# A change to a kernel

A Trainium2 kernel in raw Bass. Each change is traced through the code before it is run; then its result is given, and at the end why.

## The inputs

From the reference program:

~~~python
kernel_name = 'mk_gnn_resnorm_d1_gnn_r16_bf87d7'
_drawn_inputs = setup_inputs
def setup_inputs(seed: int=0):
    np.random.seed(seed)
    _w = jnp.asarray
    def _rec_inputs():
        import jax
        import jax.numpy as jnp
        _gk = jax.random.key(seed)
        x = 0.0002542 + 0.9999 * jax.random.normal(jax.random.fold_in(_gk, 1), (6250, 128), jnp.float32)
        src = jax.random.randint(jax.random.fold_in(_gk, 2), (100000,), 0, 6250, jnp.int32)
        dst = jnp.minimum((6250 * jax.random.uniform(jax.random.fold_in(_gk, 3), (100000,)) ** 2.0).astype(jnp.int32), 99999)
        _o = jnp.argsort(dst, stable=True)
        src = src[_o]
        dst = dst[_o]
        edge_type_4 = jax.random.randint(jax.random.fold_in(_gk, 12), (100000,), 0, 4, jnp.int32)
        return (x, src, dst, edge_type_4)
    x, src, dst, edge_type_4 = _rec_inputs()
    def _L0_gnn_setup():
        import jax, jax.numpy as jnp
        import numpy as np
        N_NODES = 6250
        N_EDGES = 40000
        D = 128
        N_REL = 4
        N_LAYERS = 3
        def _rgcn_conv(x, edge_index, edge_type, W, root, bias):
            src, dst = (edge_index[0], edge_index[1])
            x_src = x[src]
            out = x @ root + bias
            for r in range(N_REL):
                mask = (edge_type == r).astype(x.dtype)
                s = jax.ops.segment_sum(x_src * mask[:, None], dst, num_segments=N_NODES)
                c = jax.ops.segment_sum(mask, dst, num_segments=N_NODES)
                mean = s / jnp.maximum(c, 1.0)[:, None]
                out = out + mean @ W[r]
            return out
        key = jax.random.key(seed)
        k = jax.random.split(key, 6)
        edge_index = jax.random.randint(k[0], (2, N_EDGES), 0, N_NODES, dtype=jnp.int32)
        edge_type = jax.random.randint(k[1], (N_EDGES,), 0, N_REL, dtype=jnp.int32)
        x_init = jax.random.normal(k[2], (N_NODES, D), dtype=jnp.float32)
        scale = 1.0 / np.sqrt(D)
        weights = jax.random.normal(k[3], (N_LAYERS, N_REL, D, D), dtype=jnp.float32) * scale
        roots = jax.random.normal(k[4], (N_LAYERS, D, D), dtype=jnp.float32) * scale
        biases = jax.random.normal(k[5], (N_LAYERS, D), dtype=jnp.float32) * 0.01
        return {'edge_index': edge_index, 'edge_type': edge_type, 'x_init': x_init, 'weights': weights, 'roots': roots, 'biases': biases}
    _L0_gnn_all = _L0_gnn_setup()
    _L0_gnn_in = {k: v for k, v in _L0_gnn_all.items() if k in ('weights', 'roots', 'biases')}
    del _L0_gnn_all
    return {'x': x, 'src': src, 'dst': dst, 'edge_type_4': edge_type_4, 'L0_gnn_weights': _L0_gnn_in['weights'], 'L0_gnn_roots': _L0_gnn_in['roots'], 'L0_gnn_biases': _L0_gnn_in['biases']}
def setup_inputs(seed=0):
    import zlib
    import numpy as np
    out = dict(_drawn_inputs(seed))
    spreads = {}
    factors = {'L0_gnn_biases': 7.639}
    for name, (base, spread) in spreads.items():
        noise = np.random.default_rng([zlib.crc32(name.encode()), seed]).standard_normal(out[name].shape)
        drawn = base * np.exp(spread * noise) if base else spread * noise
        out[name] = jnp.asarray(drawn.astype(out[name].dtype))
    for name, factor in factors.items():
        out[name] = (out[name] * factor).astype(out[name].dtype)
    return out
~~~

## The kernel

This version passes the check below. Parts that the changes do not touch are left out, as marked.

~~~python
import math
import numpy as np
import concourse.bass as bass
import concourse.mybir as mybir
from contextlib import ExitStack
F32 = mybir.dt.float32
I32 = mybir.dt.int32
U8 = mybir.dt.uint8
BF16 = mybir.dt.bfloat16
F16 = mybir.dt.float16
F32R = mybir.dt.float32r
ALU = mybir.AluOpType
ACT = mybir.ActivationFunctionType
AX = mybir.AxisListType
P = 128
D = 128
NR = 4
NL = 3
RW = 1024
FAR = 1000000
EPS = 1e-5
# ... lines 22 to 28 stand in the diff
GATHER = 1.36, 1.25
LAST = 10
class Plan:
    def __init__(self, N, E):
        self.N, self.E = N, E
        self.NP = NP = -(-E // RW)
        self.NG = NG = -(-E // 512)
        self.NT = -(-E // P)
        self.NB = NB = -(-N // P)
        node = lambda g: N * (g / NG) ** 2
        self.need = [max(0, int((node(g) - 96) // P)) for g in range(2 * NP)]
        self.win = []
# ... lines 41 to 53 left out
        self.TH = 4 * g
        self.D = min(DENSE, len(self.win))
        self.NK = -(-N // BUCKET)
        self.parts = [NB if w < self.D else self.NK for w in range(len(self.win))]
# ... lines 58 to 64 left out
        self.NSL, self.WB = n, m
        self.quads = [list(range(a, min(a + 4, self.NK))) for a in range(0, self.NK, 4)]
        self.duos = [list(range(a, min(a + 2, self.NK))) for a in range(0, self.NK, 2)]
# ... lines 68 to 73 stand in the diff
            last = self.win[w - 1][0]
            k = min(NB, max(int(node(last) + 40) // P + 2, int(node(g) + 40) // P + 1))
# ... lines 76 to 81 left out
        self.phases, cur = [], []
# ... lines 83 to 94 left out
        self.span = [4 * (self.win[p[-1]][1] - self.win[p[0]][0]) for p in self.phases]
# ... lines 96 to 100 left out
def constants(N, E):
    pl = Plan(N, E)
    e = np.arange(P, dtype=np.float32)
    return {
# ... lines 105 to 108 left out
        "c_need": (P * np.array(pl.need, np.float32)).reshape(pl.NP, 2),
        "c_most": pl.most.reshape(pl.NP, 2),
        "c_odd": np.tile(odd_rows(P, np.float32), (P, 1)),
# ... lines 112 to 118 stand in the diff
    layers = []
    def cost(li, it):
        if it[0] == "X":
# ... lines 122 to 132 left out
        if it[0] in "BD":
# ... lines 134 to 136 left out
    for li in range(NL):
        W, KH, sparse = pl.W[li], pl.KH[li], pl.sparse[li]
        NS = len(sparse)
# ... lines 140 to 144 left out
        arrive, eaten, items = [], [], []
# ... lines 146 to 196 left out
        pace = max(1.0, (pool + sum(ntile) * gather - start - ENDING) / sum(max(cost(li, it)) for it in dense))
        due = start
        done, late = KH, list(range(KH))
# ... lines 200 to 205 stand in the diff
                flush()
            items.append(it)
# ... lines 208 to 217 left out
        def step_pool():
            nonlocal pool
            n = len(arrive)
            if n >= NS:
# ... lines 222 to 228 stand in the diff
            arrive.append(pool + land)
            return True
        while True:
# ... lines 232 to 242 left out
            free = batch or len(batches) < 2
            m = added[0] if n == NS and not dense else max(c for t, c in log if t <= pe - (SPREAD if NS - n > LAST else SPREAD / 4))
            full = pl.NB if m == NS else min(pl.need[sparse[m - 1]], pl.NB) if m > 1 else 0
            nx = dense[0] if dense else None
            x_done = not any(it[0] == "X" for it in dense)
            over = n == NS and not dense
# ... lines 249 to 268 left out
                pe += 0.9
            elif li == NL - 1 and late and added[1] == W and full >= KH:
# ... lines 271 to 277 stand in the diff
                else:
                    items.append(nx)
                if nx[0] == "F" and nx[1] + 1 < min(W, pl.D) and not pl.second[li][nx[1]] and not pl.second[li][nx[1] + 1]:
                    due = max(due, pe + (TURN if li else TURN / 2))
                p, d, a = cost(li, nx)
                due = max(due + pace * max(p, d, a), pe - BEHIND)
# ... lines 284 to 302 left out
def rgcn_kernel(nc, x, src, dst, typ, weights, roots, biases, c_ident, c_iota, c_tri, c_col, c_need,
                c_most, c_odd, c_odd16, c_irep, out):
    N, E = x.shape[0], src.shape[0]
    pl = Plan(N, E)
    NP, NG, NT, NB, NSL, TH = pl.NP, pl.NG, pl.NT, pl.NB, pl.NSL, pl.TH
# ... lines 308 to 310 left out
    R = 9
    NS = 6
# ... lines 313 to 316 left out
    AS = 3
# ... lines 318 to 320 left out
    NPB = 2
# ... lines 322 to 324 left out
    W = len(pl.win)
    NCH, NPC = len(pl.chunks), len(pl.pieces)
    NX = -(-NB // 4)
# ... lines 328 to 334 left out
    width = [c * k for (_, _, c), k in zip(pl.win, pl.parts)]
    DN, NKB, NQD, ND = pl.D, pl.NK, len(pl.quads), len(pl.duos)
# ... lines 337 to 343 stand in the diff
    ta = tv = ny = 0
    for b in range(NX):
# ... lines 346 to 351 left out
    for li, items in enumerate(layers):
        for n, it in enumerate(items):
# ... lines 354 to 360 stand in the diff
                ends_at.append(acc_total)
            elif it[0] == "C" and it[1] in pl.built[li]:
# ... lines 363 to 384 left out
                lasts.append(it[1])
    def added(li, pos):
# ... lines 387 to 394 stand in the diff
            if it[0] == "E":
                y_no[li + 1, it[1]] = len(y_no)
    piece_no, chunk_no = {}, {}
    for li, items in enumerate(layers):
        for it in items:
# ... lines 400 to 408 left out
    for li, it in ((li, it) for li, items in enumerate(layers) for it in items):
# ... lines 410 to 423 left out
    with ctx:
        sb = lambda name, shape, dt=F32: ctx.enter_context(nc.sbuf_tensor(name, shape, dt))
        ps = lambda name, shape: ctx.enter_context(nc.psum_tensor(name, shape, F32))
        sem = lambda name: ctx.enter_context(nc.semaphore(name))
# ... lines 428 to 438 left out
        for n, (li, g) in enumerate(sgroups):
# ... lines 440 to 443 left out
        ident, iota = sb("ident", [P, P]), sb("iota", [P, P])
# ... lines 445 to 447 left out
        run3 = lambda z: z.rearrange("p (a c) -> p a c", a=3)
        odd_f, odd_h = sb("odd_f", [P, P + 4]), sb("odd_h", [P, NR * P + 4], F16)
        odd128f, odd512 = rows3(odd_f[:], P), rows3(odd_h[:], NR * P)
# ... lines 451 to 465 left out
        idxc = sb("idxc", [P, NT4], I32)
        relc, wc = sb("relc", [P, NT4]), sb("wc", [P, NT4])
# ... lines 468 to 471 left out
        wt = sb("wt", [P, NL, NR, D])
        rt = sb("rt", [P, NL, D])
        bt = sb("bt", [P, NL])
        ring = sb("ring", [P, R * 512])
        S = sb("S", [P, NS, 4, P + 2])
        flat = lambda a, b: S[:, a:b].rearrange("p s i c -> p (s i c)")
# ... lines 478 to 484 left out
        assert W - DN <= 3 * NR
        def weights_of(w):
# ... lines 487 to 492 stand in the diff
        PBW = 8 * P + 12 * max(width)
        V = sb("V", [P, max(NR * P + OH + NPB * PBW // 2, 4 * WB + 4 * TH + 4 * (NP + 2) + TH // 2)])
        cap, tot, offs, adj = (V[:, i * WB:(i + 1) * WB] for i in range(4))
        blk, tmpi, tmp2 = (V[:, 4 * WB + i * TH:4 * WB + (i + 1) * TH].bitcast(I32) for i in range(3))
        relw = V[:, 4 * WB + 3 * TH:4 * WB + 4 * TH]
# ... lines 498 to 503 stand in the diff
        pb = V[:, NR * P + OH:NR * P + OH + NPB * PBW // 2].bitcast(F16).rearrange("p (v c) -> p v c", v=NPB)
# ... lines 505 to 513 left out
        zx = yst[:, :, 0:NR * D].rearrange("p s (j f) -> p s j f", f=D)
        scn = pl.SCN
# ... lines 516 to 523 stand in the diff
        row = lambda i, dt=F32: U[0:NP, i * RX:i * RX + RW].bitcast(dt)
        a_src, a_typ, a_idx, a_dstf, a_rel = row(0, I32), row(1, I32), row(3), row(4), row(5)
        a_dstx = U[0:NP, 2 * RX:3 * RX].bitcast(I32)
# ... lines 527 to 535 left out
        rep_of = lambda i: brep[:, 0:pl.span[i] * pl.parts[pl.phases[i][0]]].rearrange("p (b t) -> p b t", t=pl.span[i])
        xs = sb("xs", [P, 2, NB, D], F32R)
        with nc.sbuf_tensor("afull", [P, AF, PIECE, NR * P], F32R) as afull:
# ... lines 539 to 542 left out
        over = 2 * 2 * 4 * P + 2 * 4 * D + 6 * (NR * P + 2)
        if over < AF * PIECE * NR * P:
# ... lines 545 to 551 stand in the diff
        psG, psR = psGR[:, 0:P], psRB[:, 0:P]
        part = [psGR, psRB]
        psY = [ps("psY0", [P, 512]), ps("psY1", [P, 512])]
# ... lines 555 to 570 stand in the diff
        s_si = [sem(f"s_si{i}") for i in range(NS)]
        s_z = [sem(f"s_z{i}") for i in range(NZ)]
        s_xs = [sem(f"s_xs{i}") for i in range(YS)]
# ... lines 574 to 602 left out
        def y_stored(e, li):
            for s in range(YS):
                e.wait_ge(s_yd[s], sum(store_inc(n) for n in range(s, (li + 1) * NB, YS)))
# ... lines 606 to 617 left out
        def sync_engine(e):
# ... lines 619 to 629 left out
            e.dma_start(iota[:], c_iota).then_inc(q["s_k0"], 16)
# ... lines 631 to 643 left out
            assert n2 == N_E2
            for t, c in ((need_t, c_need), (most_t, c_most), (dumpc, c_col)):
# ... lines 646 to 654 stand in the diff
        def z_plan():
            total = [0] * NZ
            for b, ks in enumerate(lasts):
                parts = len(z_moves(ks))
# ... lines 659 to 663 left out
        def z_parts(ks):
            full = [k for k in ks if bw[k] == P]
            parts = [(0, len(full), P)] if full else []
# ... lines 667 to 676 left out
        def sp_fast(e):
            last_piece = {cc: piece_no[li, ("C", w, min(2 * k + 1, NPC - 1))] for (li, w, k), cc in chunk_no.items()}
            def load_chunk(li, w, k):
                cc = chunk_no[li, w, k]
                if cc >= AS:
                    e.wait_ge(q["s_cv"], last_piece[cc - AS] + 1)
                    e.wait_ge(s_as[cc % AS], 16 * (cc // AS))
                e.dma_start(aring[:, cc % AS, 0:len(pl.chunks[k]), :], a_view(w, k)).then_inc(s_as[cc % AS], 16)
# ... lines 685 to 695 left out
            for li, items in enumerate(layers):
                order = [(w, k) for w in range(min(pl.W[li], DN)) if w not in pl.built[li] for k in range(NCH)]
                if li:
                    before = chunk_no[li, 0, 0]
                    for s in range(AS):
                        e.wait_ge(s_as[s], 16 * len(range(s, before, AS)))
# ... lines 702 to 728 left out
                def weights_out(n):
                    g = sgroups[n][1]
                    e.wait_ge(q["s_S"], n + 1)
# ... lines 732 to 738 stand in the diff
                    e.wait_ge(q["s_pe"], n - NS + 1)
                    e.dma_start(S[:, n % NS, :, 0:P], s_dram[g].rearrange("p (i c) -> p i c", c=P)).then_inc(s_si[n % NS], 16)
                for it in items:
# ... lines 742 to 769 left out
                    elif it[0] == "C":
# ... lines 771 to 773 left out
                        if w in pl.built[li] and piece_no[li, it] == last_piece[cc]:
                            e.wait_ge(q["s_cv"], last_piece[cc] + 1)
                            e.dma_start(a_view(w, k), aring[:, cc % AS, 0:len(pl.chunks[k]), :]).then_inc(s_as[cc % AS], 16)
# ... lines 777 to 788 left out
        def branch(e, name, fast):
            e.wait_ge(q["s_fl"], 1)
            v = e.value_load(flag_i[0:1, 0:1], min_val=0, max_val=8 * P)
            with e.If(v < 1):
# ... lines 793 to 801 stand in the diff
            if spare_of(n) is None:
                ring_total[place_of(n)] += 16 * len(tiles[g])
                ring_need[n] = ring_total[place_of(n)]
# ... lines 805 to 809 left out
        def rows_at(n, i, m):
            s = spare_of(n)
            if s is None:
                at = place_of(n) * 512 + i * P
                return ring[0:m, at:at + P]
            return xn[0:m, 4 * s + i, :]
# ... lines 816 to 822 stand in the diff
                                     bass.IndirectOffsetOnAxis(ap=idxc[0:m, t:t + 1], axis=0)
                                     ).then_inc(landed(n), 16)
        def gpsimd_engine(e):
# ... lines 826 to 829 left out
            if tail:
                last = e.memset(a_dstx[0:1, 0:1], -1)
# ... lines 832 to 838 stand in the diff
                gather(e, n)
            branch(e, "POOL", pool_fast)
# ... lines 841 to 849 left out
        def pe_block(e, li, k):
            n = y_no[li, k]
            h = B[:, P * k:P * k + bw[k]]
            if li == 0:
                e.wait_ge(q["s_tA"], k // 4 + 1)
# ... lines 855 to 862 left out
            if li:
                e.wait_ge(q["s_rev"], n)
                e.transpose(psY[1][0:bw[k], P:P + D], h, ident[:])
                e.matmul(psY[1][:, 0:bw[k]], rt[:, li, :], h, start=True, stop=True).then_inc(q["s_rm"], 1)
# ... lines 867 to 889 left out
        def pe_rank(e, i):
            w0, w1 = pl.phases[i][0], pl.phases[i][-1] + 1
            n = (w1 - w0) * pl.parts[w0]
            t = tot[:, pl.at[w0]:pl.at[w0] + n]
            e.wait_ge(q["s_tot"], i + 1)
            if i == 0:
                e.wait_ge(q["s_k0"], 80)
            bases = [(psGR[:, 400 + w:401 + w], onesf[0:1, :], dstc[0:1, 4 * g:4 * g + 1])
                     for w, g in enumerate(starts)] if i == 0 else []
            pe_small(e, *bases, (psGR[:, 0:n], upper, t), (psGR[:, 256:256 + n], onesf, t))
        def pe_places(e, i):
            w0, w1 = pl.phases[i][0], pl.phases[i][-1]
            n = 4 * (pl.win[w1][1] - pl.win[w0][0])
            e.wait_ge(q["s_prod"], i + 1)
            e.wait_ge(q["s_sm"], small[0])
            m = pl.parts[w0]
            for b in range(m):
                last = e.matmul(psGR[:, 0:n], ident16[:], sc[:, b * n:(b + 1) * n], start=(b == 0), stop=(b == m - 1))
            small[0] += 1
            last.then_inc(q["s_small"], 1)
        def tensor_engine(e):
            def xt(b):
# ... lines 912 to 918 left out
                if b >= 2:
                    e.wait_ge(q["s_tA"], b - 1)
# ... lines 921 to 927 left out
            NPH = len(pl.phases)
            for k in range(NB):
# ... lines 930 to 935 left out
                if k == min(2, NB - 1):
                    e.wait_ge(q["s_tev"], 1)
                    pe_cols(e, a_dstf, ("s_dst", 1))
                if k == min(4, NB - 1):
                    e.wait_ge(q["s_tev"], 2)
# ... lines 941 to 943 left out
                if k == min(37, NB - 1):
                    e.wait_ge(q["s_tev"], 3)
# ... lines 946 to 956 left out
            pe_roots(e)
            e.wait_ge(q["s_aw"], 1)
# ... lines 959 to 971 stand in the diff
            e.wait_ge(q["s_w1"], 32)
            e.wait_ge(q["s_rev"], NB)
            for li, items in enumerate(layers):
                for pos, it in enumerate(items):
                    if it[0] == "S":
                        n = sbase[li] + it[1]
                        g = sgroups[n][1]
                        if n in loads:
                            e.wait_ge(s_si[n % NS], loads[n])
# ... lines 981 to 988 left out
                        last.then_inc(q["s_pe"], 1)
# ... lines 990 to 1016 left out
        def pe_bins(e, w, g):
# ... lines 1018 to 1027 left out
            for i in range(4):
                t = 4 * g + i
                first, end = t == 4 * a, t == 4 * b - 1
# ... lines 1031 to 1088 left out
        def pe_pick(e, li, it):
# ... lines 1090 to 1101 left out
            last.then_inc(q["s_bg"], 1)
        def pe_sums(e, li, it):
# ... lines 1104 to 1107 left out
            e.wait_ge(q["s_gv"], n + 1)
            e.wait_ge(q["s_ok"], n + 1)
# ... lines 1110 to 1114 left out
            last.then_inc(q["s_bdn"], 1)
        def act_out(e, li, k):
# ... lines 1117 to 1120 left out
            if li and n % NB == 0:
                e.wait_ge(q["s_xw"], NX * li)
            e.activation(yst[0:bw[k], n % YS, 0:NR * D], y_bank(li, k)[0:bw[k], :], ACT.Copy).then_inc(q["s_yev"], 1)
            if li:
                e.wait_ge(q["s_rm"], n + 1)
                e.activation(yst[0:bw[k], n % YS, NR * D:(NR + 1) * D], psY[1][0:bw[k], P:P + D], ACT.Copy)
                e.activation(B[:, P * k:P * k + bw[k]], psY[1][:, 0:bw[k]], ACT.Identity,
                             bias=bt[:, li:li + 1]).then_inc(q["s_rev"], 1)
        layouts = [(pl.span[i], pl.parts[p[0]]) for i, p in enumerate(pl.phases)]
        fresh = [i for i in range(2, len(layouts)) if layouts[i] != layouts[i - 1]]
        def slot_free(e, n):
            if n > 1:
                last = [v for (l, w, k), v in duo_no.items() if quad_no[l, w, k // 2] == n - 2][-1]
                e.wait_ge(q["s_bg"], last + 1)
        def scalar_engine(e):
            e.dma_start(ident[:], c_ident).then_inc(q["s_c"], 16)
            e.dma_start(xn[:, 0:nxt0, :], x[0:nxt0 * P, :].rearrange("(k p) f -> p k f", p=P)).then_inc(q["s_x0"], 16)
            e.dma_start(wt[:, 0], weights[0].rearrange("r i o -> i r o")).then_inc(q["s_w0"], 16)
            e.dma_start(rt[:, 0], roots[0]).then_inc(q["s_w0"], 16)
# ... lines 1140 to 1143 left out
            def cp(b):
                e.wait_ge(q["s_st"], b + 1)
                n = min(4 * P, N - 4 * P * b)
                e.activation(B[:, 4 * P * b:4 * P * b + n], psT[b % 2][:, 0:n], ACT.Copy).then_inc(q["s_tA"], 1)
# ... lines 1148 to 1153 left out
            for b in range(NX):
                n = min(4 * P, N - 4 * P * b)
# ... lines 1156 to 1170 stand in the diff
                w = [w for w, (a, b, _) in enumerate(pl.win) if a <= g < b][0]
                n, v = width[w], g % NPB
                e.wait_ge(q["s_pc"], g + 1)
                if g >= NPB:
                    e.wait_ge(q["s_pu"], g - NPB + 1)
# ... lines 1176 to 1179 left out
            def apart(li, it):
                n, m = quad_no[li, it[1], it[2]], len(pl.quads[it[2]])
                e.wait_ge(q["s_bt"], n + 1)
# ... lines 1183 to 1185 left out
                last.then_inc(q["s_oz"], 1)
                e.wait_ge(q["s_oz"], made[li, it[1], it[2]][1])
                e.activation(oT[:, n % 2, 0:2, 0:m * P], oT[:, n % 2, 0:2, 0:m * P], ACT.Relu, bias=dumpc[:, 6:7], scale=-1.0
                             ).then_inc(q["s_oa"], 1)
            values(0)
            lb, spread = 0, None
            for li, items in enumerate(layers):
                order = [it for it in items if it[0] == "C"]
                turned = set()
                def turn(it):
# ... lines 1196 to 1200 left out
                    if n == cbase[li] and dbase[li]:
                        e.wait_ge(q["s_bdn"], dbase[li])
                    e.wait_ge(s_as[cc % AS], 16 * (cc // AS + 1))
                    e.wait_ge(q["s_dn"], n - AF + 1)
                    e.activation(afull[:, n % AF, 0:m, :], aring[:, cc % AS, o:o + m, :], ACT.Copy).then_inc(q["s_cv"], 1)
                def handle(it):
# ... lines 1207 to 1209 left out
                    else:
                        m = len(it[1])
                        e.wait_ge(q["s_sq"], lb + 1)
                        e.activation(sd[:, 0:m], mv[:, 0:m, 1], ACT.Sqrt, bias=epst[:, 0:1]).then_inc(q["s_sd"], 1)
                        lb += 1
                held, widened = None, 0
                for pos, it in enumerate(items):
# ... lines 1217 to 1228 left out
                    elif it[0] == "B":
                        n, m = duo_no[li, it[1], it[2]], len(pl.duos[it[2]])
                        e.wait_ge(q["s_bg"], n + 1)
                        if n > 1:
                            e.wait_ge(q["s_bdn"], n - 1)
                        e.activation(gs[:, n % 2, 0:2 * D * m], tbank(t_of[li, it])[:, 0:2 * D * m], ACT.Copy).then_inc(q["s_gv"], 1)
# ... lines 1235 to 1240 left out
                    elif it[0] == "F" and it[1] + 1 == DN and it[1] + 1 < pl.W[li]:
                        if not by_dve(*spread):
                            e.wait_ge(q["s_dn"], piece_no[li, ("C", it[1], NPC - 1)] + 1)
# ... lines 1244 to 1250 left out
                    elif it[0] == "C" and it[1] in pl.built[li]:
                        _, w, kc = it
                        n, cc = piece_no[li, it], chunk_no[li, w, kc // 2]
# ... lines 1254 to 1260 stand in the diff
                            u = t_of[li, it, i]
                            e.wait_ge(q["s_bd"], of_block[w, i] + c)
                            e.activation(afull[:, n % AF, j, :], tbank(u)[:], ACT.Copy).then_inc(q["s_tA"], 1)
                        if cc >= AS:
                            e.wait_ge(s_as[cc % AS], 16 * (cc // AS))
                        e.wait_ge(q["s_tA"], t_uses[u][1])
                        e.activation(aring[:, cc % AS, half:half + m, :], afull[:, n % AF, 0:m, :], ACT.Copy).then_inc(q["s_cv"], 1)
                if held:
                    handle(held)
        def x_parts(e, it):
# ... lines 1271 to 1273 left out
            if l:
                e.wait_ge(q["s_dn"], cbase[l])
                if dbase[l]:
                    e.wait_ge(q["s_bg"], dbase[l])
            else:
                e.wait_ge(q["s_vio"], 1)
            e.wait_ge(s_xs[n % YS], 16 * sum(len(z_moves(list(range(4 * c, min(4 * c + 4, NB)))))
# ... lines 1281 to 1283 left out
        def vector_engine(e):
            done = [0]
            def link(ins):
                done[0] += 1
                ins.then_inc(q["s_v2"], 1)
                e.wait_ge(q["s_v2"], done[0])
            def cols(c, nth):
# ... lines 1291 to 1295 left out
                last.then_inc(q["s_tev"], 1)
# ... lines 1297 to 1311 left out
            e.sem_inc(q["s_idx"], 1)
# ... lines 1313 to 1320 left out
            for h in range(2):
                o = 512 * h
                last = e.scalar_tensor_tensor(a_rel[tail:NP, o:o + 512], a_dst[tail:NP, o:o + 512], float(FAR),
                                              a_rel[tail:NP, o:o + 512], ALU.is_lt, ALU.mult)
            link(last)
# ... lines 1326 to 1331 stand in the diff
            cols(dstc, 1)
            cols(relc, 2)
            e.wait_ge(q["s_tev"], 3)
            def rank_counts(i):
# ... lines 1336 to 1343 left out
                else:
                    e.wait_ge(q["s_rep"], 1 + sum(j <= i for j in fresh))
# ... lines 1346 to 1353 left out
                e.sem_inc(q["s_tot"], 1)
            def rank_scan(i):
# ... lines 1356 to 1379 left out
                e.sem_inc(q["s_prod"], 1)
            def rank_places(i):
# ... lines 1382 to 1385 left out
                e.sem_inc(q["s_sm"], 1)
# ... lines 1387 to 1393 left out
            def records():
# ... lines 1395 to 1400 left out
                for w, (a, b, _) in enumerate(pl.win):
                    e.tensor_scalar(relw[:, 4 * a:4 * b], dstc[:, 4 * a:4 * b], basew[:, w:w + 1], None, ALU.subtract)
                link(e.tensor_tensor(delta[:], basew[:, 1:W + 1], basew[:, 0:W], ALU.subtract))
                e.tensor_copy(place[:, 1, :], relw)
# ... lines 1405 to 1410 stand in the diff
            e.wait_ge(q["s_k0"], 80)
            rank_counts(0)
# ... lines 1413 to 1435 left out
            e.sem_inc(q["s_end"], 1)
# ... lines 1437 to 1445 left out
            e.sem_inc(q["s_car"], 1)
# ... lines 1447 to 1467 left out
            e.sem_inc(q["s_aw"], 1)
            e.wait_ge(q["s_tp"], 6)
            for h in range(2):
                e.tensor_copy(cf4[:, h, :], psC[h][0:NR, 4 * NP:5 * NP])
# ... lines 1472 to 1477 stand in the diff
                if i < NPH:
                    rank_counts(i)
# ... lines 1480 to 1495 left out
            e.sem_inc(q["s_vio"], 1)
# ... lines 1497 to 1502 left out
            e.sem_inc(q["s_sm"], 1)
            branch(e, "DVE", dve_fast)
        def dve_fast(e):
            done = [0]
            def link(ins):
                done[0] += 1
                ins.then_inc(q["s_v3"], 1)
                e.wait_ge(q["s_v3"], done[0])
            def build(n):
# ... lines 1512 to 1517 stand in the diff
                    last = e.tensor_scalar(run3(S[:, n % NS, i, 0:P + 1]), odd128f, relc[:, t:t + 1], wc[:, t:t + 1],
                                           ALU.is_equal, ALU.mult)
                last.then_inc(q["s_S"], 1)
# ... lines 1521 to 1526 stand in the diff
                        in_s = [s[1] for s in sums if s[0] == "S"]
                        if in_s:
                            e.wait_ge(q["s_pe"], sbase[li] + max(in_s) + 1)
# ... lines 1530 to 1537 left out
                    e.tensor_tensor(w, w, part[bank][:, j * P:(j + 1) * P], ALU.add).then_inc(q["s_acc"], 1)
            def bins(g):
                w = [w for w, (a, b, _) in enumerate(pl.win) if a <= g < b][0]
                n, v = width[w], g % NPB
                if g >= NPB:
                    e.wait_ge(q["s_pu"], g - NPB + 1)
# ... lines 1544 to 1548 left out
                e.tensor_tensor(pbc(v, n)[:, 0:n, :], pbe(v, n), of4(val0, n), ALU.mult).then_inc(q["s_pb"], 1)
            built = [0]
            def onehots(upto):
                while built[0] < min(upto, len(pairs)):
# ... lines 1553 to 1556 left out
                    n, first = batch_of[v]
# ... lines 1558 to 1605 left out
            def take(w):
                n, o = width[w], pl.slot0[w] * 1
                e.wait_ge(q["s_pu"], pl.win[w][1])
# ... lines 1609 to 1617 left out
                e.sem_inc(q["s_n1"], 1)
            def compare(li, it):
                n, m = quad_no[li, it[1], it[2]], len(pl.quads[it[2]])
                e.wait_ge(q["s_bt"], n + 1)
# ... lines 1622 to 1625 left out
                last.then_inc(q["s_ot"], 1)
            duos = [(w, k) for _, w, k in duo_no]
            def keys(n):
                w, k = duos[n]
                if n > 2:
                    e.wait_ge(q["s_bdn"], n - 2)
                for j, b in enumerate(pl.duos[k]):
                    at = pl.slot0[w] + b
                    last = e.tensor_scalar(run3(okb[:, n % 3 * 2 + j, 0:NR * P + 1]), odd512, reck[:, at:at + 1], None, ALU.is_equal)
                last.then_inc(q["s_ok"], 1)
# ... lines 1636 to 1641 stand in the diff
                for pos, it in enumerate(items):
                    if pending and it[0] != "C":
# ... lines 1644 to 1665 left out
                    elif it[0] == "X":
                        parts = x_parts(e, it)
# ... lines 1668 to 1671 left out
                    elif it[0] == "F":
# ... lines 1673 to 1675 left out
                        if w < DN:
                            e.wait_ge(q["s_dn"], piece_no[li, ("C", w, NPC - 1)] + 1)
                        else:
                            e.wait_ge(q["s_bdn"], duo_no[li, w, ND - 1] + 1)
                        e.wait_ge(q["s_mb"], 16 * (f + 1))
                        e.tensor_tensor(ms, banks_of(li, w)[:], ms, ALU.mult).then_inc(q["s_fd"], 1)
# ... lines 1682 to 1806 left out
        def general(e, name):
            token = {n: q["t" + n] for n in ("SP", "PE", "ACT", "DVE", "POOL")}
            def emit(items, i, follows):
                for n, item in enumerate(items):
                    after_this = items[n + 1] if n + 1 < len(items) else follows
                    if item[0] == "loop":
                        first = item[2][0]
# ... lines 1814 to 1826 left out
                    if dma:
# ... lines 1828 to 1833 left out
                        if to is not None:
                            e.sem_inc(token[to[0]], 1)
                    elif to is not None:
                        ins.then_inc(token[to[0]], 1)
            if name == "DVE":
                e.wait_ge(q["s_tev"], 4)
                e.wait_ge(q["s_w1"], 32)
                for n in range(AHEAD):
                    e.wait_ge(landed(n), ring_need[n])
# ... lines 1843 to 1848 stand in the diff
        block.gpsimd(gpsimd_engine)
        block.tensor(tensor_engine)
# ... lines 1851 to 1868 left out
~~~

## The check

Each version is built for the chip and then run in the instruction-level simulator with its race detector on. The run must end, and the outputs must be finite and agree with the reference within bounds. A version can fail by a data race, a semaphore race, a deadlock, NaN or inf, wrong values, a read of memory that it has not written, or a refusal by the build. The simulator fills memory that was never written with NaN and refuses most reads of bytes that still belong to an earlier tile.

## Change 1, to the kernel above

~~~diff
--- before.py
+++ after.py
@@ -22,7 +22,8 @@
 WINDOWS = (5, 13, 15)
 DENSE, FOUR, BUCKET = 5, 4, 256
 SPAN = 116
-START_PE, START_POOL = 180.0, 80.0
+START_PE, START_POOL = 185.0, 90.0
+STRAIGHT = 3
 BANK = 4
 LAG, ENDING, BEHIND, SPREAD, TURN, EASE, ROWS = 12.0, 100.0, 20.0, 10.0, 6.0, 4.0, 1.5
 CH, PIECE, TAHEAD, LATER = 4, 2, 4, 2
@@ -68,6 +69,9 @@
         self.W = [min(w, len(self.win)) for w in WINDOWS]
         self.G1 = [self.win[w - 1][1] for w in self.W]
         self.sparse = [list(range(a, NG)) for a in self.G1]
+        self.straight = range(self.W[0], self.W[0] + STRAIGHT)
+        assert self.straight.stop <= len(self.win)
+        self.sparse[0] = list(range(self.win[self.straight.stop - 1][1], NG))
         self.KH = []
         self.most = np.full(2 * NP, 2.0 * FAR, np.float32)
         for w, g in zip(self.W, self.G1):
@@ -112,7 +116,7 @@
         "c_odd16": np.tile(odd_rows(NR * P, np.float16), (P, 1)),
         "c_irep": np.tile(np.repeat(np.arange(max([P] + [c * pl.NB for _, _, c in pl.win]), dtype=np.float16), 4), (P, 1)),
     }
-def schedule(pl, R, first):
+def schedule(pl, R, first, spare):
     land = 2.5
     NPC = len(pl.pieces)
     NX = -(-pl.NB // 4)
@@ -200,6 +204,8 @@
         ready, row_at = [], 0.0
         batch, batches, added = [], [], [0, 0]
         log = [(-1e9, 0)]
+        if li == 0:
+            items.append(("A", tuple(("Z", w) for w in pl.straight)))
         def summed(it):
             nonlocal batch
             if not batch and len(batches) > 1:
@@ -222,7 +228,7 @@
                 return False
             before = n - R
             if li == 0:
-                before = -1 if n < first else n - first if n < first + R else n - R
+                before = -1 if n < first else n - R
             if before >= len(eaten):
                 return False
             pool = max(pool, eaten[before] if before >= 0 else 0.0) + ntile[n] * gather
@@ -271,7 +277,7 @@
                 items += [("L", tuple(late[a:a + 4])) for a in range(0, len(late), 4)]
                 pe += 0.25 * len(late)
                 late = []
-            elif nx and (free or nx[0] != "G") and (nx[0] != "C" or li or n >= min(first, NS)) and (n == NS or (nx[0] == "X" and not li) or due <= pe):
+            elif nx and (free or nx[0] != "G") and (nx[0] != "C" or li or n >= min(spare, NS)) and (n == NS or (nx[0] == "X" and not li) or due <= pe):
                 dense.pop(0)
                 if nx[0] == "G":
                     summed(nx)
@@ -337,7 +343,13 @@
     CUT = 4 * pl.win[DN - 1][1]
     SPARE = NB * P // 512
     FIRST = R + SPARE
-    layers = schedule(pl, R, FIRST)
+    layers = schedule(pl, R, FIRST, SPARE)
+    XT = list(range(4 * pl.win[pl.straight[0]][0], 4 * pl.win[pl.straight[-1]][1]))
+    NXT = len(XT)
+    xends = [4 * (pl.win[w][1] - pl.win[pl.straight[0]][0]) for w in pl.straight]
+    xwin = [sum(j >= n for n in xends) for j in range(NXT)]
+    NOX = 4
+    XS = (0, 1, 5)
     acc_total = 0
     acc_at, acc_of, bank_of, t_uses = {}, {}, {}, []
     banks, ends_at = 0, []
@@ -354,7 +366,7 @@
             acc_at[li, n] = acc_total
             if it[0] == "A":
                 for j, s in enumerate(it[1]):
-                    bank_of[li, s] = (banks % 2, j, ends_at[banks - 2] if banks > 1 else 0)
+                    bank_of[li, s] = ((banks + 1) % 2, j, ends_at[banks - 2] if banks > 1 else 0)
                     acc_total += 1
                     acc_of[li, s] = acc_total
                 banks += 1
@@ -387,8 +399,8 @@
         k = layers[li][pos][1]
         if k < pl.KH[li]:
             return acc_at[li, pos]
-        last = max([n for n, g in enumerate(pl.sparse[li]) if pl.need[g] <= k])
-        return acc_of[li, ("S", last)]
+        last = [n for n, g in enumerate(pl.sparse[li]) if pl.need[g] <= k]
+        return acc_of[li, ("S", last[-1])] if last else acc_of[li, ("Z", pl.straight[-1])]
     y_no = {(0, k): k for k in range(NB)}
     for li, items in enumerate(layers):
         for it in items:
@@ -487,6 +499,8 @@
             a = quarter(w)
             return cinvr[a:a + NR, w // 3, :] if w < DN else wt[a:a + NR, 0, (w - DN) // 3, :]
         cnt = sb("cnt", [NR, P])
+        xidx = sb("xidx", [P, NXT], I32)
+        nkey, nwc = sb("nkey", [P, NXT]), sb("nwc", [P, NXT])
         recr, reck = sb("recr", [P, NSL], F16), sb("reck", [P, NSL])
         WB = pl.WB
         OH = NO * (NR * P + 2) // 2 + NQ * 2 * P
@@ -498,6 +512,10 @@
         rowt = V[0:2, 4 * WB + 4 * TH:4 * WB + 4 * TH + 4 * (NP + 2)].rearrange("r (a b c) -> r a b c", a=2, b=2)
         blk16 = V[:, 4 * WB + 4 * TH + 4 * (NP + 2):4 * WB + 4 * TH + 4 * (NP + 2) + TH // 2].bitcast(F16)
         ms = V[:, 0:NR * P]
+        vfree = 4 * WB + 4 * TH + 4 * (NP + 2) + TH // 2
+        in_v = (NR * P + OH + NPB * PBW // 2 - vfree) // P
+        in_s = 4 * len(XS)
+        in_w = in_s + in_v
         ohk = V[:, NR * P:NR * P + OH - NQ * 2 * P].bitcast(F16).rearrange("p (v c) -> p v c", v=NO)[:, :, 0:NR * P + 1]
         ohs = V[:, NR * P + OH - NQ * 2 * P:NR * P + OH].bitcast(F16).rearrange("p (b c i) -> p b c i", b=NQ, i=4)
         by4 = lambda z: z.rearrange("p (c i) -> p c i", i=4)
@@ -516,8 +534,11 @@
         RX = RW + 2
         early = 10 * RX + (scn + 1) // 2
         room = early + P + 2 * (NP + 2)
-        with nc.sbuf_tensor("rows", [P, room + NB * P], F32) as U:
+        tail_at, OX = room + NB * P, NR * P + 2
+        with nc.sbuf_tensor("rows", [P, tail_at + NOX * OX], F32) as U:
             pass
+        okx = [U[:, tail_at + b * OX:tail_at + (b + 1) * OX] for b in range(NOX)]
+        xe = [flat(s, s + 1)[:, 0:NR * P] for s in XS]
         xn = U[:, room:room + NB * P].rearrange("p (k f) -> p k f", f=D)
         onesf = U[:, early:early + P]
         carry = U[0:2, early + P:early + P + 2 * (NP + 2)].rearrange("r (a c) -> r a c", a=2)
@@ -545,7 +566,7 @@
             sb("afull_rest", [P, AF * PIECE * NR * P - over])
         over = max(over, AF * PIECE * NR * P)
         aring = sb("aring", [P, AS, CH, NR * P], F16)
-        rest = room + NB * P - (2 * NB * P + over + AS * CH * NR * P // 2)
+        rest = tail_at + NOX * OX - (2 * NB * P + over + AS * CH * NR * P // 2)
         if rest > 0:
             sb("rest", [P, rest])
         psGR, psRB = ps("psGR", [P, 512]), ps("psRB", [P, 512])
@@ -555,16 +576,31 @@
         psT = [ps("psT0", [P, 512]), ps("psT1", [P, 512])]
         psD, psB = ps("psD", [P, 512]), ps("psB", [P, 512])
         psC = [psD, psB]
+        xbank = [psT[v % 2] for v in range(len(pl.straight))]
+        headed = -(-((scn + 1) // 2) // P)
+        in_t = in_w + (NL - 1) * (NR + 1)
+        ring_of = {j: headed + j - in_t for j in range(in_t, min(in_t + 4 * R - headed, NXT))}
+        ring_of.update({j: j - in_t - (4 * R - headed) for j in range(in_t + 4 * R - headed, NXT)})
+        def x_row(j):
+            if j < in_s:
+                return S[:, XS[j // 4], j % 4, 0:P]
+            if j < in_w:
+                return V[:, vfree + (j - in_s) * P:vfree + (j - in_s + 1) * P]
+            if j < in_t:
+                l, r = divmod(j - in_w, NR + 1)
+                return wt[:, 1 + l, r, :] if r < NR else rt[:, 1 + l, :]
+            return ring[:, ring_of[j] * P:(ring_of[j] + 1) * P]
         tbank = lambda u: (psT + psY)[u % TB]
         banks_of = lambda li, w: psC[pl.second[li][w]]
         names = ("s_e0 s_e1 s_e2 s_k0 s_k1 s_c s_x0 s_x1 s_x2 s_b s_w0 s_w1 s_fill s_idx s_dst s_tot s_prod s_end s_car s_aw s_vio "
                  "s_tp s_tev s_fl s_small s_sm s_st s_xt s_pb s_pc s_pv s_pu "
                  "s_ym s_rm s_yev s_rev s_tA s_tV s_S s_pe s_acc s_fin s_sq s_sd s_no s_v2 s_v3 "
                  "s_zero s_rep s_bd s_oh s_dn s_fd s_fp s_wd s_mb s_xa s_cv tSP tPE tACT tDVE tPOOL gd gp s_xw s_n1 "
-                 "s_bt s_ot s_oa s_oz s_bg s_gv s_ok s_bdn").split()
+                 "s_bt s_ot s_oa s_oz s_bg s_gv s_ok s_bdn s_xi s_xk s_xz s_xo s_xpe s_xe s_xg").split()
         q = {n: sem(n) for n in names}
         s_ring = [sem(f"s_ring{i}") for i in range(R)]
         s_spare = [sem(f"s_spare{i}") for i in range(SPARE)]
+        s_xr = [sem(f"s_xr{i}") for i in range(NXT // 4)]
         s_yd = [sem(f"s_yd{i}") for i in range(YS)]
         s_as = [sem(f"s_as{i}") for i in range(AS)]
         s_so = [sem(f"s_so{i}") for i in range(NS)]
@@ -646,9 +682,9 @@
                 e.dma_start(t[:], c).then_inc(q["s_k1"], 16)
             for k in range(NB):
                 store_y(e, 0, k)
-                if k == NB // 2:
-                    e.dma_start(wt[:, 1:3].rearrange("i l r o -> i (l r) o"), weights[1:3].rearrange("l r i o -> i (l r) o")).then_inc(q["s_w1"], 16)
-                    e.dma_start(rt[:, 1:3], roots[1:3].rearrange("l i o -> i l o")).then_inc(q["s_w1"], 16)
+            e.wait_ge(q["s_xpe"], in_t)
+            e.dma_start(wt[:, 1:3].rearrange("i l r o -> i (l r) o"), weights[1:3].rearrange("l r i o -> i (l r) o")).then_inc(q["s_w1"], 16)
+            e.dma_start(rt[:, 1:3], roots[1:3].rearrange("l i o -> i l o")).then_inc(q["s_w1"], 16)
             branch(e, "SP", sp_fast)
         N_E2 = 2 + (NP - 1 - EVEN) + (NP - 1 - EVEN)
         z_uses = {}
@@ -732,7 +768,7 @@
                     e.dma_start(s_dram[g].rearrange("p (i c) -> p i c", c=P), S[:, n % NS, :, 0:P]).then_inc(s_so[n % NS], 16)
                 def weights_in(n):
                     g = sgroups[n][1]
-                    first = g - pl.G1[0]
+                    first = g - pl.sparse[0][0]
                     e.wait_ge(s_so[first % NS], stores[first])
                     if n - NS in stores:
                         e.wait_ge(s_so[n % NS], stores[n - NS])
@@ -793,9 +829,9 @@
                 fast(e)
             with e.Else():
                 general(e, name)
-        place_of = lambda n: n if n < R else (n - FIRST) % R
-        spare_of = lambda n: n - R if R <= n < FIRST else None
-        before_of = lambda n: n - FIRST if n < FIRST + R else n - R
+        place_of = lambda n: (n - SPARE + 2) % R
+        spare_of = lambda n: n if n < SPARE else None
+        taken_by = [max([j + 1 for j, t in ring_of.items() if t // 4 == i], default=0) for i in range(R)]
         ring_total = [0] * R
         ring_need = {}
         for n, (_, g) in enumerate(sgroups):
@@ -816,7 +852,9 @@
         def gather(e, n):
             li, g = sgroups[n]
             if n >= FIRST:
-                e.wait_ge(q["s_pe"], before_of(n) + 1)
+                e.wait_ge(q["s_pe"], n - R + 1)
+            elif spare_of(n) is None and taken_by[place_of(n)]:
+                e.wait_ge(q["s_xpe"], taken_by[place_of(n)])
             for i, t in enumerate(tiles[g]):
                 m = rows_of[t]
                 e.indirect_dma_start(rows_at(n, i, m), None, Y[li % 2],
@@ -832,7 +870,12 @@
             last.then_inc(q["s_fill"], 1)
             e.wait_ge(q["s_fill"], 1)
             e.memset(U[:, 10 * RX:early], 0.0).then_inc(q["s_zero"], 1)
-            e.wait_ge(q["s_tev"], 1)
+            e.wait_ge(q["s_xi"], 1)
+            for j in range(NXT):
+                if ring_of.get(j, headed) < headed:
+                    e.wait_ge(q["s_prod"], 1)
+                e.indirect_dma_start(x_row(j), None, x, bass.IndirectOffsetOnAxis(ap=xidx[:, j:j + 1], axis=0)
+                                     ).then_inc(s_xr[j // 4], 16)
             e.wait_ge(q["s_prod"], 1)
             y_stored(e, 0)
             for n in range(AHEAD):
@@ -959,13 +1002,47 @@
             for h in range(2):
                 e.transpose(psC[h][0:NR, 4 * NP:5 * NP], cfirst[:, h, :], ident[0:NP, 0:NP])
             pe_cols(e, a_w, ("s_aw", 1))
-            for i in range(1, NPH):
-                pe_rank(e, i)
-                pe_places(e, i)
+            assert NPH == 4
+            pe_straight(e, 0, 3)
+            pe_rank(e, 1)
+            pe_straight(e, 3, 17)
+            pe_places(e, 1)
+            pe_straight(e, 17, 20)
+            pe_rank(e, 2)
+            pe_straight(e, 20, 21)
+            pe_places(e, 2)
+            pe_straight(e, 21, 24)
+            pe_turned(e, 0)
+            pe_rank(e, 3)
+            pe_straight(e, 24, 37)
+            pe_places(e, 3)
+            pe_straight(e, 37, 41)
+            pe_turned(e, 1)
+            pe_straight(e, 41, 45)
             e.wait_ge(q["s_vio"], 1)
             pe_small(e, (psGR[0:1, 410:411], viol[:, 3:4], onesf[:, 0:1]),
                      *[(psGR[0:1, h * NP:(h + 1) * NP], chk[:, 5 + h:6 + h], ident[0:NP, 0:NP]) for h in range(2)])
+            pe_straight(e, 45, NXT)
+            pe_turned(e, 2)
             branch(e, "PE", pe_fast)
+        def pe_straight(e, a, b):
+            for j in range(a, b):
+                v = xwin[j]
+                first = j == (xends[v - 1] if v else 0)
+                if first and v == 0:
+                    e.wait_ge(q["s_tA"], NX)
+                if first and v > 1:
+                    e.wait_ge(q["s_xe"], v - 1)
+                if j % 4 == 0:
+                    e.wait_ge(s_xr[j // 4], 64)
+                e.wait_ge(q["s_xo"], j + 1)
+                e.matmul(xbank[v][:], x_row(j), okx[j % NOX][:, 0:NR * P], start=first, stop=(j == xends[v] - 1)
+                         ).then_inc(q["s_xpe"], 1)
+        def pe_turned(e, v):
+            e.wait_ge(q["s_xe"], v + 1)
+            for r in range(NR):
+                last = e.matmul(psRB[:, v * P:(v + 1) * P], wt[:, 0, r, :], xe[v][:, r * P:(r + 1) * P], start=(r == 0), stop=(r == NR - 1))
+            last.then_inc(q["s_xg"], 1)
         def pe_fast(e):
             e.wait_ge(q["s_tev"], 4)
             e.wait_ge(q["s_sm"], 1 + 2 * len(pl.phases))
@@ -1156,15 +1233,46 @@
                 e.wait_ge(q["s_rm"], min(4 * b + 4, NB))
                 e.activation(B[:, 4 * P * b:4 * P * b + n], psY[b % 2][:, 0:n], ACT.Identity,
                              bias=bt[:, 0:1]).then_inc(q["s_rev"], min(4, NB - 4 * b))
-            e.wait_ge(q["s_aw"], 1)
-            for i in range(1, len(pl.phases)):
-                if i == 1 or i in fresh:
-                    if i > 1:
-                        e.wait_ge(q["s_tot"], i)
-                    m = pl.parts[pl.phases[i][0]]
-                    e.activation(rep_of(i), iota[:, 0:m].unsqueeze(2).to_broadcast([P, m, pl.span[i]]), ACT.Copy).then_inc(q["s_rep"], 1)
+            def repeated(i):
+                if i > 1:
+                    e.wait_ge(q["s_tot"], i)
+                m = pl.parts[pl.phases[i][0]]
+                e.activation(rep_of(i), iota[:, 0:m].unsqueeze(2).to_broadcast([P, m, pl.span[i]]), ACT.Copy).then_inc(q["s_rep"], 1)
+            def zeroed(i):
                 e.wait_ge(q["s_small"], 2 * i)
                 e.activation(sc, onesf[:, 0:1].to_broadcast([P, sc.shape[1]]), ACT.Copy, scale=0.0).then_inc(q["s_zero"], 1)
+            def x_apart(j):
+                if j >= NOX:
+                    e.wait_ge(q["s_xpe"], j - NOX + 1)
+                e.activation(run3(okx[j % NOX][:, 0:NR * P + 1]), odd512, ACT.Abs, bias=nkey[:, j:j + 1]).then_inc(q["s_xz"], 1)
+            def x_ones(a, b):
+                x_apart(a)
+                for j in range(a, b):
+                    if j + 1 < b:
+                        x_apart(j + 1)
+                    e.wait_ge(q["s_xz"], j + 1)
+                    o = okx[j % NOX][:, 0:NR * P]
+                    e.activation(o, o, ACT.Relu, bias=wc[:, XT[j]:XT[j] + 1], scale=nwc[:, j:j + 1]).then_inc(q["s_xo"], 1)
+            def x_out(v):
+                e.wait_ge(q["s_xpe"], xends[v])
+                e.activation(xe[v], xbank[v][:], ACT.Copy).then_inc(q["s_xe"], 1)
+            assert fresh == [2, 3] and len(pl.phases) == 4
+            e.wait_ge(q["s_aw"], 1)
+            repeated(1)
+            zeroed(1)
+            e.wait_ge(q["s_xk"], 1)
+            x_ones(0, 5)
+            repeated(2)
+            x_ones(5, 21)
+            zeroed(2)
+            x_out(0)
+            repeated(3)
+            x_ones(21, 24)
+            zeroed(3)
+            x_ones(24, 36)
+            x_out(1)
+            x_ones(36, NXT)
+            x_out(2)
             branch(e, "ACT", act_fast)
         def act_fast(e):
             def values(g):
@@ -1254,7 +1362,7 @@
                         c, m, half = pl.win[w][2], len(pl.pieces[kc]), kc % 2 * PIECE
                         if n == 0:
                             e.wait_ge(q["s_vio"], 1)
-                            e.wait_ge(q["s_pe"], FIRST)
+                            e.wait_ge(q["s_pe"], SPARE)
                         if n >= AF:
                             e.wait_ge(q["s_dn"], n - AF + 1)
                         for j, i in enumerate(pl.pieces[kc]):
@@ -1326,6 +1434,7 @@
             e.sem_inc(q["s_dst"], 1)
             cols(idxc, 0)
             e.wait_ge(q["s_tev"], 1)
+            e.tensor_scalar(xidx[:], idxc[:, XT[0]:XT[-1] + 1], 2, None, ALU.arith_shift_right).then_inc(q["s_xi"], 1)
             e.tensor_scalar(blk[:, 0:CUT], idxc[:, 0:CUT], 9, None, ALU.arith_shift_right)
             link(e.tensor_scalar(blk[:, CUT:TH], idxc[:, CUT:TH], 10, None, ALU.arith_shift_right))
             e.tensor_copy(blk16, blk)
@@ -1405,6 +1514,7 @@
                 e.tensor_reduce(viol[:, 1:2], relw, AX.X, ALU.max)
                 link(e.scalar_tensor_tensor(relw, tmpi, float(P), relw, ALU.mult, ALU.add))
                 e.tensor_scalar(val1[:], relw, 1.0, None, ALU.add)
+                e.tensor_scalar(nkey[:], relw[:, XT[0]:XT[-1] + 1], -1.0, None, ALU.mult)
                 link(e.tensor_scalar(viol[:, 1:2], viol[:, 1:2], float(P - 1), None, ALU.is_gt))
             e.wait_ge(q["s_c"], 16)
             e.tensor_copy(ident16[:], ident[:])
@@ -1472,6 +1582,8 @@
             cols(wc, 5)
             e.wait_ge(q["s_tev"], 4)
             link(e.reciprocal(wc[:, 4 * pl.G1[0]:NT4], wc[:, 4 * pl.G1[0]:NT4]))
+            link(e.tensor_scalar(nwc[:], wc[:, XT[0]:XT[-1] + 1], -1.0, None, ALU.mult))
+            e.sem_inc(q["s_xk"], 1)
             e.wait_ge(q["s_tp"], 6)
             NPH = len(pl.phases)
             for i in range(1, NPH + 1):
@@ -1512,6 +1624,8 @@
                 g = sgroups[n][1]
                 if n >= NS:
                     e.wait_ge(q["s_pe"], n - NS + 1)
+                elif n in XS:
+                    e.wait_ge(q["s_xg"], XS.index(n) + 1)
                 if n - NS in stores:
                     e.wait_ge(s_so[n % NS], stores[n - NS])
                 for i, t in enumerate(tiles[g]):
@@ -1521,6 +1635,8 @@
             def add(li, sums):
                 for i, it in enumerate(sums):
                     g = sgroups[sbase[li] + it[1]][1] if it[0] == "S" else pl.win[it[1]][0]
+                    if it[0] == "Z":
+                        e.wait_ge(q["s_xg"], it[1] - pl.straight[0] + 1)
                     v = e.value_load(base_ap[0:1, base_col(g):base_col(g) + 1], min_val=0, max_val=NW - P)
                     if i == 0:
                         e.wait_ge(q["s_rev"], (li + 1) * NB)
@@ -1636,6 +1752,7 @@
             for n in range(SHEAD):
                 build(n)
             y_stored(e, 0)
+            e.wait_ge(q["s_xpe"], in_w)
             bins(0)
             lb, pending, spread = 0, None, None
             for li, items in enumerate(layers):
@@ -1843,6 +1960,7 @@
                 e.wait_ge(q["s_yev"], NB)
                 e.wait_ge(q["s_rev"], NB)
                 y_stored(e, 0)
+                e.wait_ge(q["s_xg"], len(pl.straight))
                 e.sem_inc(token["DVE"], 1)
             emit(steps, None, None)
         block.sync(sync_engine)
~~~

### Trace

1. Hunks in order.
- Constants: START_PE, START_POOL, STRAIGHT = 3.
- Plan: `straight` = windows 5..7 (W[0] = 5); `sparse[0]` starts after window 7.
- schedule: takes `spare`; layer 0 begins with an item ("A", Z5 Z6 Z7); `before` is n − R from n ≥ first.
- XT, NXT, xends, xwin, NOX = 4, XS = (0, 1, 5); `bank_of` parity flipped; `added` falls back to a Z entry.
- New tiles xidx, nkey, nwc; vfree, in_v, in_s, in_w; U grows by NOX·OX; views okx (U), xe (S slots 0, 1, 5); `rest`.
- xbank = psT0, psT1, psT0; `x_row` over S, V, wt/rt[1:3], ring; seven new semaphores and s_xr.
- SP: the w1 loads move behind s_xpe. `weights_in` base. place_of, spare_of, taken_by.
- Pool: x gathers. PE: pe_straight, pe_turned into psRB. ACT: x_apart, x_ones, x_out. DVE: xidx, nkey, nwc, waits on s_xg and s_xpe.

2. Sizes. NB = 49, SPARE = 49·128 // 512 = 12, FIRST = 21. in_s = 12, in_t = in_w + 10. The PE cuts (17..20, 21..24, 41..45) and ACT's x_out(0) after x_ones(5, 21) put xends[0] at or below 20 and xends[1] at or below 36. The window table is left out. okx adds 4·514·4 = 8224 bytes per partition to U; the total cannot be formed from the printed lines.

3. Do S slots 0, 1, 5 serve both as rows and as xe without overlap in time? Rows j = 0..11 lie in slots XS[0..2]. `x_out(v)` writes xe[v] after `e.wait_ge(q["s_xpe"], xends[v])`. s_xpe is incremented on each matmul, so xends[0] ≥ 12 covers all of them; window 5 with x_out(0) placed after 21 ones fits that. pe_turned reads xe[v] after `s_xe ≥ v+1`, and `build(n)` overwrites slot n in XS only after `s_xg ≥ XS.index(n)+1`. Each handover has a wait.

4. Does the okx rotation hold? x_apart(j) writes okx[j%4] after `s_xpe ≥ j−3`, the matmul j−4 that read it. The Relu of j waits `s_xz ≥ j+1`; s_xz has one incrementer, in j order. PE waits `s_xo ≥ j+1`. For j = 4: waits matmul 0, writes, Relu after s_xz ≥ 5, matmul after s_xo ≥ 5. The Abs of 4 follows the Relu of 0 through s_xo and s_xpe. Values: Relu(wc − wc·|iota − relw|) gives wc at the match and zero elsewhere for positive wc. Closed.

5. Does the ACT/PE interleave form a cycle? Relu j, except the last of each x_ones call, is issued after x_apart(j+1), which needs matmul j−3.
- x_ones(0,5): x_apart(4) needs matmul 0, which needs Relu 0, issued earlier.
- repeated(2) waits s_tot ≥ 2, the same count pe_rank(1) waits for; the DVE loop producing it follows `s_xk` on DVE.
- x_ones(5,21) needs matmuls up to 16, all inside pe_straight(3,17). zeroed(2) then waits `s_small ≥ 4`: rank 0, places 0, rank 1, places 1. pe_places(1) follows matmul 16, which needs Relu 16, issued before.
- zeroed(3) needs s_small ≥ 6, that is pe_places(2), after matmul 20; Relu 20 is earlier. x_out(0) needs matmul xends[0]−1 ≤ 19.
- pe_turned(0) needs x_out(0), issued before repeated(3). pe_rank(3) needs s_tot ≥ 4 from counts after repeated(3).
- Window 7's first matmul waits `s_xe ≥ 1`, and pe_turned(1) after matmul 40 needs x_out(1), issued before x_ones(36, NXT).
No cycle among the printed waits.

6. PSUM banks. xbank[0] = psT0 is first written after `s_tA ≥ NX` = 13, the last `cp` read of psT. psT1 follows in PE order behind the same wait. Window 7 reuses psT0 after x_out(0). Open groups in psT and psGR are different banks. pe_turned uses `start=(r == 0)` three times in psRB at columns 0, 128, 256; the Trainium skill, "PSUM — Partial Sum Buffer", says such a start clears bits and not data, so finished groups survive. Does DVE read psRB while PE still writes it? The Z batch is banks = 0, so bank (0+1)%2 = 1 = psRB, j = 0..2, matching v. `add` runs in dve_fast, after `build(n)`; if SHEAD reaches slot 5, s_xg ≥ 3 is already met. SHEAD is left out. Other users of psRB, through psR, are also left out.

7. w1 loads. Rows in_w..in_t−1 live in wt/rt[1:3]; SP loads them after `s_xpe ≥ in_t`, and those matmuls waited for the gathers with `s_xr ≥ 64`. Readers wait `s_w1 ≥ 32` in pe_fast and general. wt[:, 0] in pe_turned was needed by earlier blocks. Ordered.

8. Semaphore s_xr[j//4]: four DMAs, one wait at the full 64, which no partial sum meets. Closed.

9. Rows in V. They start at vfree, above cap..blk16, but inside pb. `bins(0)` waits `s_xpe ≥ in_w`, and later onehots follow it on DVE. Whether anything in the left-out prologue writes ohk, ohs or pb is not printed.

10. Ring. Tiles headed..35 take rows first; tiles below `headed` wait `s_prod ≥ 1`, the wait that the old ring gathers used. Later sparse gathers n = 12..20 go to places (n−10)%9 = 2..8, 0, 1, each after `s_xpe ≥ taken_by` where rows took its place. n = 21 goes to place 2 after s_pe ≥ 13, group 12. Groups 0..11 now use xn spares; the C item waits `s_pe ≥ SPARE`. Gathers to xn wait `y_stored(e, 0)` as before. `headed` is derived from scn, so a buffer sized by scn overlays the head of ring. `zeroed(i)` rewrites sc for i = 1..3 and pe_places reads it in phases 1..3; if sc were that buffer and rows wrapped into tiles below `headed` while it still covered them, they would collide. The sc definition is left out, as is the value of NXT − in_t, so this cannot be followed.

11. New DVE neighbours. `xidx` is written after `s_tev ≥ 1` on DVE, so idxc is complete; Pool's removed `s_tev` wait is implied by `s_xi`. `nkey` reads relw after the `link` on the scalar_tensor_tensor; its completion is covered by the later `link` of nwc before `sem_inc(s_xk)`. The call site of records() is left out; if it came after s_xk, nkey would be unwritten. nwc reads wc after the linked reciprocal, whose range starts at 4·G1[0], equal to XT[0]. A shift on int32 with int32 output matches the neighbouring blk line.

12. Does U's new tail overlay live data? okx starts at tail_at, past xn, inside xs/afull/aring space or `rest`. The aring loads in sp_fast are left out as to their first wait. The last okx read is matmul NXT−1; chunk loads for unbuilt windows come after C items, which wait s_pe ≥ 12, behind PE's straight work. `rest` is enlarged so later allocations stay clear.

13. Weighing. No printed line gives a certain fault. Open places are unprinted: sc against the ring head, aring against okx, psRB readers, the SBUF total. The riskiest new access is the Pool gather into ring and S rows, closed by `e.wait_ge(q["s_xpe"], taken_by[place_of(n)])` and `e.wait_ge(q["s_xg"], XS.index(n) + 1)`. The forecast is a pass, with a data race as the likeliest alternative.

Verdict before the run: it passes the check (chance of passing: 57 in 100).

### Result

The version failed with a data race.

~~~text
PsumBankConflict: PSUM bank conflict (core 0): DVE READ(psRB) and the earlier PE WRITE(psRB) both use PSUM bank 1, partitions 0-31, and nothing orders them: the earlier instruction is PE instruction #446 and engine DVE is only synchronized with PE instructions through #439.
Prior Instruction I-8695 :  PE Matmult out=[dt.float32@psRB_set+256:[[512, 128], [1, 128]]] in=[dt.float32@S_set+2984:[[3120, 128], [1, 128]], dt.float32@wt_set+384:[[1536, 128], [1, 128]]] start_tensor_calc=False stop_tensor_calc=True tile_size=(128, 128) tile_position=(0, 0)  update:S[s_xg]++1
Current Instruction I-25678 : DVE TensorTensor out=[dt.float32@node_set:R[DVE_tmp_25681][[6400, 128], [1, 128]]] in=[dt.float32@node_set:R[DVE_tmp_25681][[6400, 128], [1, 128]], dt.float32@psRB_set:[[512, 128], [1, 128]]] op=AluOpType.add  update:S[s_acc]++1
~~~

## Trying a fix

Step 6 raised this question but left it open. The message's DVE TensorTensor reads psRB at column 0: `add` of ("Z", 5). PE #446 writes psRB+256 from S_set+2984 and wt_set+384. S slot 5 starts at 5·520 = 2600, and 2600 + 384 = 2984, so this is r = 3 of `pe_turned(e, 2)`. DVE is ordered with PE only through #439. The change's wait, `it[1] - pl.straight[0] + 1`, asks 1, 2, 3 for columns 0, 128, 256. It orders each window's columns, yet the three products share one bank and the same partitions, so reading the first can collide with writing the third. Every Z read must follow the last product. Waiting in `add` for `len(pl.straight)` keeps the layout; the general path already waits for that count.

~~~diff
--- before.py
+++ after.py
@@ -1637,5 +1637,5 @@
                     g = sgroups[sbase[li] + it[1]][1] if it[0] == "S" else pl.win[it[1]][0]
                     if it[0] == "Z":
-                        e.wait_ge(q["s_xg"], it[1] - pl.straight[0] + 1)
+                        e.wait_ge(q["s_xg"], len(pl.straight))
                     v = e.value_load(base_ap[0:1, base_col(g):base_col(g) + 1], min_val=0, max_val=NW - P)
                     if i == 0:
~~~

The count 3 comes from the last matmul of `pe_turned(e, 2)`, so all writes of the straight products to psRB precede the first Z read. No cycle arises: PE and ACT issue that work before their branches, and the old third Z read needed the same count. No space or counter changes. Left-out uses of aring over okx, or the altered ring places, could still hide a later fault, but a pass is likelier. Chance of passing: 80 in 100.

The patched version passed the check.

The pass confirms that holding the first Z read behind the third increment of `s_xg` ends the reported conflict; the patched version was not run on a chip. The patch cures the fault. It gives up only the chance for DVE to add the products of earlier windows before PE has finished `pe_turned(e, 2)`. The straight windows, their layout and their counters stay, and the printed lines show no second place to mend.

## Why change 1 failed

The rule comes from the Trainium skill, "PSUM — Partial Sum Buffer": two engines must be kept apart per bank and quadrant, even on disjoint columns. Before the change, S batches were protected by `e.wait_ge(q["s_pe"], sbase[li] + max(in_s) + 1)`, a wait for the whole batch. A chip would be harmed whenever the two accesses overlap: the page reports a collision error and mostly wrong read data.

The trace in hindsight. Step 6 asked the right question, "Does DVE read psRB while PE still writes it?", then left it on "if SHEAD reaches slot 5, s_xg ≥ 3 is already met". It never quoted the wait that the diff adds to `add`. It cited the PSUM page for the written-bits and passed over the same page's bank collision rule. Setting that wait beside the printed `max(in_s) + 1` wait, and noting that `pe_turned(e, 2)` is PE's last work before `branch`, would have shown an unguarded read unless an unseen value happened to cover it. SHEAD is left out, but the message settles the point: DVE was ordered with PE only through #439, so no `build(5)` with its wait for the third `s_xg` increment came before that read.

Step 13 is therefore false in listing "psRB readers" as unprinted so far as the deciding reader goes: that read and its wait were printed. It also ranked the Pool gathers as riskiest. Step 3 assumed xends[0] ≥ 12 without proof, and it needs less: `x_out(v)` overwrites only slot XS[v], whose rows are 4v to 4v + 3, so windows of at least one group of four tiles suffice. Step 5 is also wrong to put all the matmuls that `x_ones(5, 21)` needs inside `pe_straight(e, 3, 17)`: matmuls 0 to 2 are in `pe_straight(e, 0, 3)`, which comes earlier, so its conclusion does not change.

To carry over. When a change packs several matmul results into columns of one PSUM bank, check that each access by one engine is ordered, before or after, with every access by another engine to the same bank and quadrant, not just with those to its own columns. Evaluate the reader's printed wait value instead of relying on an earlier wait that may cover it.
